# A change to a kernel

A Trainium2 kernel in raw Bass. Each change is traced through the code before it is run; then its result is given, and at the end why.

## The inputs

From the reference program:

~~~python
kernel_name = 'mk_xattn_ffn_d2_seqx_r4_1ce000'
~~~

The reference program's inputs, by name, type and shape:

~~~text
x: float32 [16, 128, 256]
ctx_1024: float32 [16, 128, 256]
L0_xattn_igate_kernel: float32 [768, 4]
L0_xattn_igate_bias: float32 [4]
L0_xattn_fgate_kernel: float32 [768, 4]
L0_xattn_fgate_bias: float32 [4]
L0_xattn_outnorm_scale: float32 [256]
L0_ffn_w_gate: float32 [768, 256]
L0_ffn_w_up: float32 [768, 256]
L0_ffn_w_down: float32 [256, 768]
L1_xattn_w_q: float32 [256, 256]
L1_xattn_b_q: float32 [256]
L1_xattn_w_k: float32 [256, 256]
L1_xattn_b_k: float32 [256]
L1_xattn_w_v: float32 [256, 256]
L1_xattn_b_v: float32 [256]
L1_xattn_w_o: float32 [256, 256]
L1_xattn_b_o: float32 [256]
L1_ffn_w_router: float32 [256, 8]
L1_ffn_wi: float32 [8, 256, 1024]
L1_ffn_wo: float32 [8, 1024, 256]
~~~

## The kernel

This version passes the check below. Parts that the changes do not touch are left out, as marked.

~~~python
from contextlib import ExitStack
import numpy as np
import concourse.bass as bass
from concourse import mybir
F32 = mybir.dt.float32
BF16 = mybir.dt.bfloat16
I32 = mybir.dt.int32
U32 = mybir.dt.uint32
I16 = mybir.dt.int16
U16 = mybir.dt.uint16
ALU = mybir.AluOpType
ACT = mybir.ActivationFunctionType
AX = mybir.AxisListType
P = 128
ROUND = 12582912.0
QMAX = 32767.0
TINY = 1e-12
EPS = 1e-5
def steps(eng, n, stages):
    deepest = max(lag for _, lag in stages)
    total = n + deepest
    first = deepest + 2
    turns = max(0, (n - first) // 2)
    if turns < 2:
        turns = 0
    def one(s):
        for fn, lag in stages:
            b = s - lag
            if 0 <= b < n:
                fn(b, b % 2, b // 2)
    last = first + 2 * turns if turns else first
    for s in range(first):
        one(s)
    if turns:
        with eng.Fori(0, turns) as i:
            for d in range(2):
                for fn, lag in stages:
                    b = first + d - lag
                    fn(2 * i + b, b % 2, i + b // 2)
    for s in range(last, total):
        one(s)
def at(t, b):
    if isinstance(b, int):
        return t[:, b]
    ap = t[:, bass.ds(b, 1)]
    return ap.squeeze(1)
def cols(b, n):
    return bass.ds(b * n, n)
def free_after(eng, sem, b, per=1):
    if isinstance(b, int) and b < 2:
        return
    eng.wait_ge(sem, (b - 1) * per)
def build(nc, A, out, STOP=99):
    x_d = A["x"].rearrange("b s d -> s b d")
    ctx_d = A["ctx_1024"].rearrange("b s d -> s b d")
    NB, S, D = A["x"].shape
    KD = D // P
    NH0 = A["L0_xattn_igate_bias"].shape[0]
    DH0 = D // NH0
    FF = A["L0_ffn_w_gate"].shape[0]
    FT = FF // P
    DH1, NH1 = 16, D // 16
    NE = A["L1_ffn_w_router"].shape[1]
# ... lines 64 to 69 left out
    SELW = P + NG * SPARE
    BLK = 32
    assert S == P and NB == 16 and D == 256
    ctx = ExitStack()
    with ctx:
        def sb(name, shape, dt=F32):
            return ctx.enter_context(nc.sbuf_tensor(name, shape, dt))
        def sem(name):
            return ctx.enter_context(nc.semaphore(name))
        RW = D + NE
        xr_d = nc.dram_tensor("token_rows", (NB * S, RW), F32, kind="Internal").ap()
        out_rows = out.rearrange("b s d -> (b s) d")
        ident = sb("ident", [P, P])
        ones = sb("ones", [P, P])
        tri = sb("tri", [P, P])
        stri = sb("stri", [P, P], BF16)
        onesb = sb("onesb", [P, P], BF16)
        cidx = sb("cidx", [P, SELW], BF16)
        ids = sb("ids", [P, NB, 2], BF16)
        pidx = sb("pidx", [P, 2], I32)
        par = sb("par", [P, 2])
        gb = sb("gb", [P, 2 * NH0])
        oscale = sb("oscale", [P, D])
        bv = sb("bv", [P, D])
        bo = sb("bo", [P, D])
        bq = sb("bq", [P, KD])
        bk = sb("bk", [P, KD])
        wgate_g = sb("wgate_g", [P, 6, 2 * NH0])
        wrt = sb("wrt", [P, KD, NE])
        wT = [sb(f"wT{n}", [P, KD, D]) for n in range(4)]
        wupT = sb("wupT", [P, KD, FF])
        wgtT = sb("wgtT", [P, KD, FF])
        wdnT = sb("wdnT", [P, FT, D])
        X = sb("X", [P, NB, D])
        XIT = sb("XIT", [P, KD * NB * S])
        KT = sb("KT", [P, KD, NB * S])
        V = sb("V", [P, NB, NH1, DH1 + 1])
        T = sb("T", [P, 2, D])
        XCT = sb("XCT", [P, 2, 4, P])
        Cu = sb("Cu", [P, 2, D])
        arena = sb("arena", [P, 2 * FT * NB * S])
        def view(o, *shape):
            n = int(np.prod(shape))
            names = "abcd"[:len(shape)]
            ap = arena[:, o:o + n]
            if len(shape) == 1:
                return ap
# ... lines 117 to 126 left out
        XL = view(0, NB, D)
        CX = view(HALF, NB, D)
        WN = view(HALF + 4096, 3, 1536)
        LN = view(HALF + 4096 + 4608, 4, KD, D)
# ... lines 131 to 142 left out
        PR = view(0, 2, NH1, P)
        PT = view(4096, 2, NH1, P)
        KM = view(8192, 2, KD, 2, P)
        QT = view(9216, 2, KD, P)
        AO = view(9728, 2, D)
# ... lines 148 to 151 left out
        YG = view(7984, 3, D)
        SEL = view(8752, 2 * NB * SELW // 2).bitcast(BF16).rearrange("p (u b c) -> p u b c", u=2, b=NB)
        XR = view(12160, NB, RW)
        WI = view(16384, 2, KD, NF)
        WO = view(20480, 2, NFT, D)
# ... lines 157 to 184 left out
        rm = sb("rm", [P, 2, NH1])
        rs = sb("rs", [P, 2, NH1])
        LG = XR[:, :, D:]
# ... lines 188 to 191 left out
        token = sb("token", [P, NE, 3], U32)
        RT = [XIT[:, 256 * n:256 * n + 256] for n in range(5)]
        OH, pos, tmp = (RT[n].rearrange("p (k b e) -> p k b e", k=TOPK, b=NB) for n in (0, 1, 2))
        tot, inc = (RT[n].rearrange("p (g e k t) -> p g e k t", g=NG, e=NE, k=TOPK) for n in (3, 4))
# ... lines 196 to 204 left out
        ids_f = XIT[:, 2560:2560 + 2 * NB].rearrange("p (b c) -> p b c", b=NB)
# ... lines 206 to 208 left out
        ps = [pA[:, i, :] for i in range(4)] + [pB[:, i, :] for i in range(2)] + [pC[:, i, :] for i in range(2)]
# ... lines 210 to 226 left out
        def W_b(b):
            return WN[:, :, :].rearrange("p m (k c) -> p (m k) c", c=BLK)[:, cols(b, WB), :]
        def S_b(t, b):
            return t[:, :, :].rearrange("p m k -> p (m k)")[:, cols(b, WB)]
        def H_b(b):
            return H[:, cols(b, NH0), :].rearrange("p h d -> p (h d)")
        def F_b(t, b):
            return t[:, :, cols(b, P)]
        @block.sync
        def _(sp):
            def bcast(dst, src):
                sp.dma_start(dst, src.partition_broadcast(P)).then_inc(s["small_in"], 16)
            def late(dst, src):
                sp.dma_start(dst, src.partition_broadcast(P)).then_inc(s["late_in"], 16)
            def quarter(dst, src, q, name):
                sp.dma_start(dst[:, 4 * q:4 * q + 4, :], src[:, 4 * q:4 * q + 4, :]).then_inc(s[name], 16)
# ... lines 243 to 245 left out
            sp.dma_start(gk[:, :, 0:NH0], A["L0_xattn_igate_kernel"].rearrange("(k p) h -> p k h", p=P)).then_inc(s["small_in"], 16)
            sp.dma_start(gk[:, :, NH0:], A["L0_xattn_fgate_kernel"].rearrange("(k p) h -> p k h", p=P)).then_inc(s["small_in"], 16)
# ... lines 248 to 253 left out
            sp.dma_start(WN[:, 0, :].rearrange("p (t d) -> p t d", t=FT), A["L0_ffn_w_up"].rearrange("(t p) d -> p t d", p=P)).then_inc(s["wbig_in"], 16)
            sp.dma_start(WN[:, 1, :].rearrange("p (t d) -> p t d", t=FT), A["L0_ffn_w_gate"].rearrange("(t p) d -> p t d", p=P)).then_inc(s["wbig_in"], 16)
            sp.dma_start(WN[:, 2, :].rearrange("p (t d) -> p t d", t=KD), A["L0_ffn_w_down"].rearrange("(t p) d -> p t d", p=P)).then_inc(s["wbig_in"], 16)
# ... lines 257 to 259 left out
            sp.dma_start(bk[:, :], A["L1_xattn_b_k"].rearrange("(k p) -> p k", p=P), allow_slow_non_contiguous=True).then_inc(s["late_in"], 16)
            sp.dma_start(bq[:, :], A["L1_xattn_b_q"].rearrange("(k p) -> p k", p=P), allow_slow_non_contiguous=True).then_inc(s["late_in"], 16)
            sp.dma_start(wrt[:, :, :], A["L1_ffn_w_router"].rearrange("(k p) e -> p k e", p=P)).then_inc(s["late_in"], 16)
            for n, nme in ((1, "k"), (2, "v"), (0, "q"), (3, "o")):
                sp.dma_start(LN[:, n], A[f"L1_xattn_w_{nme}"].rearrange("(k p) d -> p k d", p=P)).then_inc(s[f"w{nme}_in"], 16)
            if STOP <= 1:
                sp.wait_ge(s["dump"], 1)
                sp.dma_start(out.rearrange("b s d -> s b d"), X[:, :, :]).then_inc(s["out_done"], 16)
                sp.wait_ge(s["out_done"], 16)
                return
            def ctx_again(b, u, h):
                if isinstance(b, int) and b < 2:
                    sp.wait_ge(s["tr2_done"], NB)
                free_after(sp, s["tr4_done"], b)
                sp.dma_start(Cu[:, u, :], at(ctx_d, b)).then_inc(s[f"ctx_in{u}"], 16)
            steps(sp, NB, [(ctx_again, 0)])
            if STOP <= 3:
                sp.wait_ge(s["dump"], 1)
                sp.dma_start(out.rearrange("b s d -> s b d"), X[:, :, :]).then_inc(s["out_done"], 16)
                sp.wait_ge(s["out_done"], 16)
                return
            def weights_in(e, u, h):
                if isinstance(e, int) and e < 2:
                    sp.wait_ge(s["gm_ready"], 4)
                free_after(sp, s["h_done"], e, NFT)
                sp.dma_start(WI[:, u], A["L1_ffn_wi"][bass.ds(e, 1)].squeeze(0).rearrange("(k p) f -> p k f", p=P)).then_inc(s[f"wi_in{u}"], 16)
            def weights_out(e, u, h):
                free_after(sp, s["ec_done"], e, 3)
                sp.dma_start(WO[:, u], A["L1_ffn_wo"][bass.ds(e, 1)].squeeze(0).rearrange("(k p) f -> p k f", p=P)).then_inc(s[f"wo_in{u}"], 16)
            weights_in(0, 0, 0)
            weights_out(0, 0, 0)
            weights_in(1, 1, 0)
            weights_out(1, 1, 0)
            for q in range(XQ):
                sp.wait_ge(s["x3_ready"], 4 * q + 4)
                sp.dma_start(out.rearrange("b s d -> s b d")[:, 4 * q:4 * q + 4, :], X[:, 4 * q:4 * q + 4, :]).then_inc(s["x3_out"], 16)
            xr = xr_d.rearrange("(b p) d -> p b d", p=P)
            for q in range(XQ):
                sp.wait_ge(s["xr_ready"], 4 * q + 4)
                sp.dma_start(xr[:, 4 * q:4 * q + 4, 0:D], XR[:, 4 * q:4 * q + 4, 0:D]).then_inc(s["xr_out"], 16)
            sp.wait_ge(s["probs"], 1)
            sp.dma_start(xr[:, :, D:], LG[:, :, :]).then_inc(s["xr_out"], 16)
            def both(e, u, h):
                if isinstance(e, int) and e < 2:
                    return
                weights_in(e, u, h)
                weights_out(e, u, h)
            steps(sp, NE, [(both, 0)])
            sp.wait_ge(s["rows_out"], 16 * 3 * NE)
            sp.wait_ge(s["x3_out"], 16 * XQ)
        @block.gpsimd
        def _(pool):
            link = chain(pool, "pool_chain")
            nc.gpsimd.memset(ones[:, :], 1.0)
            nc.gpsimd.memset(onesb[:, :], 1.0)
            nc.gpsimd.memset(zT[:, :], 0.0)
            nc.gpsimd.memset(V[:, :, :, DH1:], 1.0)
            nc.gpsimd.memset(VU[:, :, :, DH0:], 1.0)
            link(nc.gpsimd.memset(ident[:, :], 0.0))
            nc.gpsimd.affine_select(out=ident[:, :], in_=ident[:, :], compare_op=ALU.not_equal, fill=1.0,
                                    base=0, pattern=[[-1, P]], channel_multiplier=1)
            nc.gpsimd.affine_select(out=tri[:, :], in_=ones[:, :], compare_op=ALU.is_ge, fill=0.0,
                                    base=0, pattern=[[1, P]], channel_multiplier=-1)
            nc.gpsimd.affine_select(out=stri[:, :], in_=onesb[:, :], compare_op=ALU.is_gt, fill=0.0,
                                    base=0, pattern=[[1, P]], channel_multiplier=-1)
            nc.gpsimd.iota(pidx[:, 0:1], pattern=[[0, 1]], base=0, channel_multiplier=1).then_inc(s["consts"], 1)
            def w_scale(b, u, h):
                pool.wait_ge(s["w_step"], 5 * b + 5)
                nc.gpsimd.tensor_tensor(W_b(b), W_b(b), S_b(wsc, b).unsqueeze(2).broadcast_to([P, WB, BLK]), ALU.mult).then_inc(s["w_q"], 1)
            steps(pool, NB, [(w_scale, 0)])
            def causal(b, u, h):
                pool.wait_ge(s["c_ready"], b + 1)
                nc.gpsimd.tensor_tensor(HC[:, u], HC[:, u], tri[:, :].unsqueeze(1).broadcast_to([P, NH0, P]), ALU.mult).then_inc(s["c_masked"], 1)
            def copy_v(b, u, h):
                free_after(pool, s["av_done"], b)
                c = at(CX, b).rearrange("p (h d) -> p h d", h=NH0)
                nc.gpsimd.tensor_tensor(VU[:, u, :, 0:DH0], c, ones[:, 0:DH0].unsqueeze(1).broadcast_to([P, NH0, DH0]), ALU.mult).then_inc(s["v_copied"], 1)
            pool.wait_ge(s["c_in"], 16 * XQ)
            steps(pool, NB, [(copy_v, 0), (causal, 0)])
# ... lines 339 to 343 left out
            steps(pool, NB, [(h_scale, 0)])
            if STOP <= 1:
                return
            def v_bias(b, u, h):
                pool.wait_ge(s["kv_copied"], b + 1)
                v = at(V, b)[:, :, 0:DH1]
                nc.gpsimd.tensor_tensor(v, v, bv[:, :].rearrange("p (h d) -> p h d", h=NH1), ALU.add).then_inc(s["v_biased"], 1)
            steps(pool, NB, [(v_bias, 0)])
            if STOP <= 2:
                return
            def split_keys(b, u, h):
# ... lines 355 to 357 left out
                for r in range(2):
                    last = nc.gpsimd.tensor_tensor(KM[:, u, :, r, :], KT[:, :, cols(b, P)], par[:, r:r + 1].unsqueeze(2).broadcast_to([P, KD, P]), ALU.mult)
                last.then_inc(s["km_ready"], 1)
            def add_bo(b, u, h):
                pool.wait_ge(s["xn3"], b + 1)
                nc.gpsimd.tensor_tensor(at(X, b), at(X, b), bo[:, :], ALU.add).then_inc(s["bo_added"], 1)
            steps(pool, NB, [(split_keys, 0), (add_bo, 0)])
            if STOP <= 3:
                return
            nc.gpsimd.iota(rank8[:, :, :], pattern=[[0, NB], [-1, NE]], base=NE, channel_multiplier=0,
                           allow_small_or_imprecise_dtypes=True)
            nc.gpsimd.iota(cidx_f, pattern=[[1, SELW]], base=1, channel_multiplier=0, allow_small_or_imprecise_dtypes=True)
            nc.gpsimd.iota(ids_f[:, :, 0], pattern=[[P, NB]], base=-NB * P, channel_multiplier=0, allow_small_or_imprecise_dtypes=True)
            nc.gpsimd.iota(ids_f[:, :, 1], pattern=[[0, NB]], base=0, channel_multiplier=1, allow_small_or_imprecise_dtypes=True)
# ... lines 372 to 374 left out
            link(nc.gpsimd.iota(segm[:, :], pattern=[[0, NG * NE], [1, TOPK * TG]], base=0,
                                channel_multiplier=0, allow_small_or_imprecise_dtypes=True))
            nc.gpsimd.tensor_scalar(segm[:, :], segm[:, :], 1.0, None, ALU.min).then_inc(s["tables"], 1)
            def indirect(e, c, dram, sbuf, gather):
                n = P if c < 2 else ROWS - 2 * P
                where = bass.IndirectOffsetOnAxis(ap=token[0:n, e, c:c + 1], axis=0)
# ... lines 381 to 387 left out
            for t in range(NE + 3):
                if t < NE:
# ... lines 390 to 405 left out
        def _(act):
# ... lines 407 to 412 left out
            def copy_t(b, u, h):
                act.wait_ge(s["tr_done"], b + 1)
                free_after(act, s["g_done"], b)
                nc.scalar.activation(XCT[:, u], ps[u][:, :].rearrange("p (k n) -> p k n", k=4), ACT.Copy).then_inc(s["xct_ready"], 1)
            steps(act, NB, [(copy_t, 0)])
# ... lines 418 to 429 left out
            def copy_u(b, u, h):
                act.wait_ge(s["av_done"], b + 1)
                nc.scalar.activation(at(HU, b), pC[:, u, 0:NH0 * (DH0 + 1)].rearrange("p (h d) -> p h d", h=NH0), ACT.Copy).then_inc(s["u_copied"], 1)
            steps(act, NB, [(decay, 0), (copy_u, 2)])
            rsqrt(1, NB * NH0)
            act.wait_ge(s["head_stat"], 1)
            def head_norm(b, u, h):
                for n in range(NH0 - 1):
                    r = H[:, cols(b * NH0 + n, 1), :].squeeze(1)
                    last = nc.scalar.activation(r, r, ACT.Identity, scale=rstd[:, cols(b * NH0 + n, 1)], bias=s2[:, cols(b * NH0 + n, 1)])
                last.then_inc(s["h_normed"], 1)
            steps(act, NB, [(head_norm, 0)])
            rsqrt(2, NB)
            for n in range(13):
# ... lines 444 to 449 left out
                nc.scalar.activation(dst, ps[2 + n % 2][:, :].rearrange("p (k c) -> p k c", k=2), ACT.Copy).then_inc(s["wtr_copied"], 1)
            if STOP <= 1:
                return
            def copy_x(b, u, h):
                act.wait_ge(s["tr3_done"], b + 1)
                nc.scalar.activation(XITv[:, :, cols(b, P)], ps[u][:, 0:2 * P].rearrange("p (k n) -> p k n", k=2), ACT.Copy).then_inc(s["xit_ready"], 1)
            def evacuate(dst, name, c, f):
                act.wait_ge(s[f"{name}_done"], c * FT + f + 1)
                nc.scalar.activation(dst[:, f, cols(c, 512)], ps[2 + f][:, :], ACT.Copy).then_inc(s[f"{name}_out"], 1)
# ... lines 459 to 470 left out
            def g_to_int(b, u):
                free_after(act, s["gs_done"], b)
                nc.scalar.activation(GI[:, u], F_b(G, b), ACT.Copy, scale=sc[:, 7:8]).then_inc(s["g_int"], 1)
            def up_chunk(c):
                for f in range(FT):
# ... lines 476 to 488 left out
                    nc.scalar.activation(SI[:, u], SG[:, u], ACT.Copy, scale=65536.0).then_inc(s["sig_int"], 1)
# ... lines 490 to 497 left out
            def up_int(b, u, h):
                free_after(act, s["prod"], b)
                nc.scalar.activation(UI[:, u], F_b(U, b), ACT.Copy, scale=sc[:, 6:7]).then_inc(s["u_int"], 1)
            def copy_c4(b, u, h):
                act.wait_ge(s["tr4_done"], b + 1)
                free_after(act, s["kv_done"], b)
                nc.scalar.activation(XCT[:, u, 2:4], ps[u][:, 0:2 * P].rearrange("p (k n) -> p k n", k=2), ACT.Copy).then_inc(s["xct4_ready"], 1)
            def keys_values(b, u, h):
                act.wait_ge(s["kv_done"], b + 1)
                for k in range(KD):
                    nc.scalar.activation(KT[:, k, cols(b, P)], ps[2 + u][:, k * P:(k + 1) * P], ACT.Identity, bias=bk[:, k:k + 1])
                nc.scalar.activation(at(V, b)[:, :, 0:DH1], ps[2 + u][:, 2 * P:4 * P].rearrange("p (h d) -> p h d", h=NH1), ACT.Copy).then_inc(s["kv_copied"], 1)
            act.wait_ge(s["late_in"], 16 * 6)
            steps(act, NB, [(copy_c4, 0), (up_int, 0), (keys_values, 1)])
# ... lines 512 to 514 left out
            def xt_copy(b, u, h):
                act.wait_ge(s["c_tr"], b + 1)
                free_after(act, s["c_q"], b)
                nc.scalar.activation(XCT[:, u, 0:2], ps[4][:, 0:2 * P].rearrange("p (k n) -> p k n", k=2), ACT.Copy).then_inc(s["c_xt"], 1)
# ... lines 519 to 527 left out
            def pt_copy(b, u, groups):
                for g in groups:
                    act.wait_ge(s["pt_tr"], b * 4 + g + 1)
                    nc.scalar.activation(PT[:, u, 4 * g:4 * g + 4, :], pC[:, g % 2, :].rearrange("p (k n) -> p k n", k=4), ACT.Copy).then_inc(s["pt_ready"], 1)
            def pt_first(b, u, h):
                free_after(act, s["pv_done"], b)
                pt_copy(b, u, (0, 1))
            def pt_rest(b, u, h):
                pt_copy(b, u, (2, 3))
            def at_copy(b, u, h):
                act.wait_ge(s["a_tr"], b + 1)
                free_after(act, s["o_done"], b)
                nc.scalar.activation(AT[:, u], ps[4][:, 0:2 * P].rearrange("p (k n) -> p k n", k=2), ACT.Copy).then_inc(s["at_ready"], 1)
            steps(act, NB, [(exps, 2), (xt_copy, 0), (q_out, 0), (pt_first, 2), (at_copy, 3), (pt_rest, 2)])
            rsqrt(4, NB)
            if STOP <= 3:
                return
            def xt4(b, u, h):
                act.wait_ge(s["d_tr"], b + 1)
                free_after(act, s["d_lg"], b)
                nc.scalar.activation(XCT[:, u, 0:2], ps[u][:, 0:2 * P].rearrange("p (k n) -> p k n", k=2), ACT.Copy).then_inc(s["d_xt"], 1)
            steps(act, NB, [(xt4, 0)])
            act.wait_ge(s["lg_sub"], 1)
            nc.scalar.activation(LG[:, :, :], LG[:, :, :], ACT.Exp).then_inc(s["lg_exp"], 1)
            def xet(e, u, h):
                act.wait_ge(s["xe_tr"], e + 1)
                free_after(act, s["h_done"], e, NFT)
                for k in range(KD):
                    last = nc.scalar.activation(XET[:, u, k, :], ps[k][:, 0:ROWS], ACT.Copy)
                last.then_inc(s["xet_ready"], 1)
            def relu(e, u, h):
                free_after(act, s["ec_done"], e, 3)
                for f in range(NFT):
                    act.wait_ge(s["h_done"], e * NFT + f + 1)
                    nc.scalar.activation(HT[:, u, f, :], ps[2 + f % 2][:, 0:ROWS], ACT.Relu).then_inc(s["h_relu"], 1)
            steps(act, NE, [(relu, 1), (xet, 0)])
        @block.vector
        def _(dve):
# ... lines 566 to 582 left out
            def normed(dst, b):
                return V_.tensor_scalar(dst, at(X, b), mean[:, cols(b, 1)], rstd[:, cols(b, 1)], ALU.subtract, ALU.mult)
# ... lines 585 to 593 left out
            moments(0, NB, D)
# ... lines 595 to 597 left out
            def norm1(b, u, h):
                free_after(dve, s["tr_done"], b)
                V_.tensor_copy(Cu[:, u, :], at(CX, b))
                normed(T[:, u, :], b).then_inc(s["xln_ready"], 1)
            def w_block(b, u, h):
# ... lines 603 to 611 left out
                V_.tensor_tensor(w, w, in_.unsqueeze(2).broadcast_to([P, WB, BLK]), ALU.mult).then_inc(s["w_step"], 1)
                dve.wait_ge(s["w_step"], 5 * b + 4)
                V_.tensor_scalar(w, w, ROUND, -ROUND, ALU.add, ALU.add).then_inc(s["w_step"], 1)
            steps(dve, NB, [(norm1, 0), (w_block, 4)])
            dve.wait_ge(s["g_done"], NB)
            V_.tensor_tensor(GA[:, :, :], ps[6][:, 0:NB * 2 * NH0].rearrange("p (b g) -> p b g", b=NB), gb[:, :].unsqueeze(1).broadcast_to([P, NB, 2 * NH0]),
# ... lines 618 to 635 left out
            def norm2(b, u, h):
# ... lines 637 to 639 left out
                V_.tensor_copy(MAu[:, u, :], at(AG, b))
                V_.tensor_copy(Cu[:, u, :], at(CX, b))
                normed(T[:, u, :], b).then_inc(s["xln2_ready"], 1)
            def copy_c(b, u, h):
# ... lines 644 to 647 left out
                V_.tensor_scalar(XCT[:, u, 0:2], ps[u][:, 0:2 * P].rearrange("p (k n) -> p k n", k=2), 0.125, None, ALU.mult)
                V_.tensor_copy(XCT[:, u, 2:4], ps[u][:, 2 * P:4 * P].rearrange("p (k n) -> p k n", k=2)).then_inc(s["c_copied"], 1)
# ... lines 650 to 655 left out
            def finish(b, u, h):
                dve.wait_ge(s["u_copied"], b + 1)
                d = den[:, u]
                rowsum = at(HU, b)[:, :, DH0]
                V_.scalar_tensor_tensor(out=d[:, 0], in0=rowsum, scalar=-1.0, in1=rowsum, op0=ALU.mult, op1=ALU.max).then_inc(s["fin"], 1)
                dve.wait_ge(s["fin"], 5 * b + 1)
                V_.tensor_tensor(d[:, 1], d[:, 0], at(nm, b), ALU.max).then_inc(s["fin"], 1)
# ... lines 663 to 667 left out
                V_.tensor_tensor(H[:, cols(b, NH0), :], at(HU, b)[:, :, 0:DH0], d[:, 1].unsqueeze(2).broadcast_to([P, NH0, DH0]), ALU.mult).then_inc(s["fin"], 1)
            def head_stats(b, u, h):
                dve.wait_ge(s["fin"], 5 * b + 5)
                for n in range(NH0):
                    last = V_.bn_stats(ST[:, cols(b * NH0 + n, 1), :].squeeze(1), H[:, cols(b * NH0 + n, 1), :].squeeze(1))
                last.then_inc(s["hst"], 1)
            dve.wait_ge(s["fgate_act"], 2)
            steps(dve, NB, [(copy_c, 1), (norm2, 0), (weigh, 2), (finish, 4), (head_stats, 5)])
# ... lines 676 to 678 left out
            def last_head(b, u, h):
                r = H[:, cols(b * NH0 + NH0 - 1, 1), :].squeeze(1)
                V_.tensor_scalar(r, r, mean[:, cols(b * NH0 + NH0 - 1, 1)], rstd[:, cols(b * NH0 + NH0 - 1, 1)], ALU.subtract, ALU.mult).then_inc(s["last_normed"], 1)
            def add_heads(b, u, h):
                dve.wait_ge(s["h_scaled"], b + 1)
                V_.tensor_tensor(at(X, b), at(X, b), H_b(b), ALU.add).then_inc(s["x1_ready"], 1)
            def stats2(b, u, h):
                dve.wait_ge(s["x1_ready"], b + 1)
                V_.bn_stats(at(ST, b), at(X, b)).then_inc(s["row_stats"], 1)
            steps(dve, NB, [(last_head, 0), (add_heads, 2), (stats2, 3)])
            dve.wait_ge(s["row_stats"], NB)
            moments(2, NB, D)
            if STOP <= 1:
                V_.tensor_copy(T[:, 0, 0:1], X[:, 0, 0:1]).then_inc(s["dump"], 1)
                return
            def global_max(k, n):
                dve.wait_ge(s["gmT"], k + 1)
                link(V_.tensor_reduce(gr[0:n, 1:2], ps[5 if k == 3 else 0][0:n, 0:P], AX.X, ALU.max))
                V_.tensor_scalar(gd[0:n, 0:n], ident[0:n, 0:n], gr[0:n, 1:2], None, ALU.mult).then_inc(s["gr_ready"], 1)
                dve.wait_ge(s["gm_all"], k + 1)
            def xl(b, u, h):
                normed(at(XL, b), b).then_inc(s["xl_ready"], 1)
            def xl_max(b, u, h):
                dve.wait_ge(s["xl_ready"], b + 1)
                V_.tensor_reduce(am[:, 0, cols(b, 1)], at(XL, b), AX.X, ALU.max, apply_absolute_value=True).then_inc(s["xl_max"], 1)
            steps(dve, NB, [(xl, 0), (xl_max, 1)])
# ... lines 705 to 709 left out
            def x_int(b, u):
                V_.tensor_scalar(at(XL, b), at(XL, b), sc[:, 1:2], ROUND, ALU.mult, ALU.add).then_inc(s["offset"], 1)
                dve.wait_ge(s["offset"], b + 1)
                free_after(dve, s["tr3_done"], b)
                V_.tensor_scalar(T[:, u, :], at(XL, b), -ROUND, QMAX, ALU.add, ALU.min).then_inc(s["xi_ready"], 1)
            def piece_max(t, name, c, f):
                dve.wait_ge(s[f"{name}_out"], c * FT + f + 1)
                V_.tensor_reduce(am[:, 0 if name == "gate" else 1, cols(c * FT + f, 1)], t[:, f, cols(c, 512)], AX.X, ALU.max,
# ... lines 718 to 740 left out
            def gs_max(b):
                dve.wait_ge(s["gs_done"], b + 1)
                V_.tensor_reduce(am[:, 0, cols(b, 1)], F_b(G, b), AX.XY, ALU.max, apply_absolute_value=True).then_inc(s["gs_max"], 1)
# ... lines 744 to 775 left out
            def product_max(b, u, h):
                dve.wait_ge(s["prod"], b + 1)
                V_.tensor_reduce(am[:, 0, cols(b, 1)], F_b(U, b), AX.XY, ALU.max, apply_absolute_value=True).then_inc(s["prod_max"], 1)
            steps(dve, NB, [(g2_int, 0), (product_max, 2), (product, 1)])
# ... lines 780 to 792 left out
            def residual(b, u, h):
                dve.wait_ge(s["down_done"], b + 1)
                V_.scalar_tensor_tensor(out=at(X, b), in0=ps[6 + u][:, 0:D], scalar=sc[:, 18:19], in1=at(X, b), op0=ALU.mult, op1=ALU.add).then_inc(s["x2_ready"], 1)
            def stats3(b, u, h):
                dve.wait_ge(s["x2_ready"], b + 1)
                V_.bn_stats(at(ST, b), at(X, b)).then_inc(s["row_stats"], 1)
            steps(dve, NB, [(o_int, 0), (residual, 1), (stats3, 2)])
            dve.wait_ge(s["row_stats"], 2 * NB)
            V_.tensor_scalar(bq[:, :], bq[:, :], 0.25, None, ALU.mult)
            moments(3, NB, D)
            if STOP <= 2:
                V_.tensor_copy(T[:, 0, 0:1], X[:, 0, 0:1]).then_inc(s["dump"], 1)
                return
            def add_attn(b, u, h):
                dve.wait_ge(s["o_done"], b + 1)
                dve.wait_ge(s["bo_added"], b + 1)
                V_.tensor_tensor(at(X, b), ps[4][:, 2 * P:4 * P], at(X, b), ALU.add).then_inc(s["x3_ready"], 1)
            def stats4(b, u, h):
                dve.wait_ge(s["x3_ready"], b + 1)
                V_.bn_stats(at(ST, b), at(X, b)).then_inc(s["row_stats"], 1)
            def norm3(b, u, h):
                free_after(dve, s["c_tr"], b)
                normed(T[:, u, :], b).then_inc(s["xn3"], 1)
            def attn_out(b, u, h):
                dve.wait_ge(s["pv_done"], b + 1)
                o = ps[5][:, 0:NH1 * (DH1 + 1)].rearrange("p (h d) -> p h d", h=NH1)
                V_.reciprocal(rs[:, u, :], o[:, :, DH1]).then_inc(s["rs_ready"], 1)
                dve.wait_ge(s["rs_ready"], b + 1)
                free_after(dve, s["a_tr"], b)
                V_.tensor_tensor(AO[:, u, :].rearrange("p (h d) -> p h d", h=NH1), o[:, :, 0:DH1],
                                 rs[:, u, :].unsqueeze(2).broadcast_to([P, NH1, DH1]), ALU.mult).then_inc(s["ao_ready"], 1)
            def softmax(b, u, h):
                dve.wait_ge(s["scores"], b + 1)
                sco = pA[:, :, :].rearrange("p j (k n) -> p (j k) n", n=P)
                V_.tensor_reduce(rm[:, u, :], sco, AX.X, ALU.max).then_inc(s["rm_ready"], 1)
                dve.wait_ge(s["rm_ready"], b + 1)
                free_after(dve, s["pv_done"], b)
                V_.tensor_tensor(PR[:, u], sco, rm[:, u, :].unsqueeze(2).broadcast_to([P, NH1, P]), ALU.subtract).then_inc(s["s_sub"], 1)
            steps(dve, NB, [(softmax, 2), (add_attn, 4), (attn_out, 3), (norm3, 0), (stats4, 4)])
            dve.wait_ge(s["row_stats"], 3 * NB)
            moments(4, NB, D)
            if STOP <= 3:
                V_.tensor_copy(T[:, 0, 0:1], X[:, 0, 0:1]).then_inc(s["dump"], 1)
                return
            def norm4(b, u, h):
                free_after(dve, s["d_tr"], b)
                normed(T[:, u, :], b).then_inc(s["xn4"], 1)
                normed(at(XR, b)[:, 0:D], b).then_inc(s["xr_ready"], 1)
            steps(dve, NB, [(norm4, 0)])
            dve.wait_ge(s["tables"], 1)
            V_.tensor_copy(cidx[:, :], cidx_f)
            V_.tensor_copy(ids[:, :, :], ids_f)
            dve.wait_ge(s["d_lg"], NB)
            logits = ps[2][:, 0:NB * NE].rearrange("p (b e) -> p b e", b=NB)
            def per_e(ap):
                return ap.unsqueeze(2).broadcast_to([P, NB, NE])
            link(V_.tensor_reduce(r1[:, :], logits, AX.X, ALU.max))
            V_.tensor_tensor(LG[:, :, :], logits, per_e(r1[:, :]), ALU.subtract).then_inc(s["lg_sub"], 1)
            dve.wait_ge(s["lg_exp"], 1)
            link(V_.tensor_reduce(r1[:, :], LG[:, :, :], AX.X, ALU.add))
            link(V_.reciprocal(r1[:, :], r1[:, :]))
            V_.tensor_tensor(LW[:, :, :], LG[:, :, :], per_e(r1[:, :]), ALU.mult)
            V_.tensor_tensor(LG[:, :, :], LG[:, :, :], per_e(r1[:, :]), ALU.mult).then_inc(s["probs"], 1)
            dve.wait_ge(s["probs"], 1)
# ... lines 857 to 866 left out
            for g in range(NG):
                for k in range(TOPK):
                    last = V_.tensor_copy(tot[:, g, :, k, :], ps[5][:, 0:TOPK * NB * NE].rearrange("p (k g t e) -> p k g e t", k=TOPK, g=NG, t=TG)[:, k, g])
# ... lines 870 to 874 left out
            for g in range(NG):
                for k in range(TOPK):
                    last = V_.tensor_tensor(pos[:, k, g * TG:(g + 1) * TG, :],
                                            ps[4][:, 0:TOPK * NB * NE].rearrange("p (k g t e) -> p k g t e", k=TOPK, g=NG, t=TG)[:, k, g],
# ... lines 879 to 887 left out
            def select(e, u, h):
                free_after(dve, s["id_done"], e)
                V_.tensor_tensor(SEL[:, u], placeb[:, :, cols(e, 1)].broadcast_to([P, NB, SELW]),
                                 cidx[:, :].unsqueeze(1).broadcast_to([P, NB, SELW]), ALU.is_equal).then_inc(s["sel_ready"], 1)
            def number(e, u, h):
# ... lines 893 to 898 left out
                for n, c, c1 in chunks:
                    last = V_.tensor_scalar(token[0:n, cols(e, 1), c:c1].squeeze(1), num[0:n, u, c:c1], float(NB * S), None, ALU.add)
                last.then_inc(s["token_ready"], 1)
            def gate_column(e, u, h):
                dve.wait_ge(s[f"xe_in{u}"], 48 * (h + 1))
                free_after(dve, s["y_ready"], e, 3)
                V_.tensor_copy(gcol[:, u, :], XE[:, u, :, bass.ds(D + e, 1)].squeeze(2)).then_inc(s["gcol_ready"], 1)
            def add_rows(e, u, h):
                dve.wait_ge(s["yg_in"], 48 * (e + 1))
                dve.wait_ge(s["gcol_ready"], e + 1)
                for c in range(3):
                    n = P if c < 2 else ROWS - 2 * P
                    dve.wait_ge(s["ec_done"], e * 3 + c + 1)
                    V_.scalar_tensor_tensor(out=YG[0:n, c, :], in0=ps[4 + c][0:n, 0:D], scalar=gcol[0:n, u, c:c + 1], in1=YG[0:n, c, :],
                                            op0=ALU.mult, op1=ALU.add).then_inc(s["y_ready"], 1)
            steps(dve, NE, [(number, 1), (select, 0), (add_rows, 4), (gate_column, 2)])
        @block.tensor
        def _(pe):
            mm, tr = nc.tensor.matmul, nc.tensor.transpose
            pe.wait_ge(s["consts"], 1)
            def ctx_cols(u, k):
                return Cu[:, u, k * P:(k + 1) * P]
            def turn(b, u, h):
                pe.wait_ge(s["xln_ready"], b + 1)
                free_after(pe, s["xct_ready"], b)
                for k in range(KD):
                    tr(ps[u][:, k * P:(k + 1) * P], T[:, u, k * P:(k + 1) * P], ident[:, :])
                for k in range(KD):
                    last = tr(ps[u][:, (2 + k) * P:(3 + k) * P], ctx_cols(u, k), ident[:, :])
                last.then_inc(s["tr_done"], 1)
            def gates(b, u, h):
                pe.wait_ge(s["xct_ready"], b + 1)
                for k in range(4):
                    last = mm(ps[6][:, cols(b, 2 * NH0)], XCT[:, u, k, :], wgate_g[:, k, :], start=(k == 0), stop=(k == 3))
                last.then_inc(s["g_done"], 1)
            pe.wait_ge(s["gw_ready"], 1)
            steps(pe, NB, [(turn, 0), (gates, 1)])
            pe.wait_ge(s["fgate_dve"], 2)
            mm(ps[7][:, 256:256 + NB * NH0], tri[:, :], lf[:, :, :].rearrange("p b h -> p (b h)"), start=True, stop=True).then_inc(s["fgate_pe"], 1)
            pe.wait_ge(s["fgate_dve"], 3)
            tr(ps[7][0:NB * NH0, 0:P], Acol[:, :, :].rearrange("p b h -> p (b h)"), ident[:, :]).then_inc(s["fgate_pe"], 1)
            pe.wait_ge(s["fgate_dve"], 4)
            tr(ps[7][:, P:P + NB * NH0], mT[:, :], ident[0:NB * NH0, 0:NB * NH0]).then_inc(s["fgate_pe"], 1)
            def turn2(b, u, h):
                pe.wait_ge(s["xln2_ready"], b + 1)
                free_after(pe, s["c_copied"], b)
                for k in range(KD):
                    tr(ps[u][:, k * P:(k + 1) * P], T[:, u, k * P:(k + 1) * P], ident[:, :])
                for k in range(KD):
                    last = tr(ps[u][:, (2 + k) * P:(3 + k) * P], ctx_cols(u, k), ident[:, :])
                last.then_inc(s["tr2_done"], 1)
            def spread_max(b, u, h):
                free_after(pe, s["decay"], b)
                for n in range(NH0):
                    last = tr(ps[2 + u][:, n * P:(n + 1) * P], MAu[:, u, n:n + 1].broadcast_to([P, P]), ident[:, :])
                last.then_inc(s["mb_done"], 1)
            def scores0(b, u, h):
# ... lines 956 to 958 left out
                for n in range(NH0):
                    r = DH0 * (n % 2)
                    last = mm(pB[:, n % 2, (n // 2) * P:(n // 2 + 1) * P], XCT[r:r + DH0, u, 2 + n // 2, :], XCT[r:r + DH0, u, n // 2, :], start=True, stop=True)
                last.then_inc(s["qk_done"], 1)
            def values0(b, u, h):
# ... lines 964 to 969 left out
                for n in range(NH0):
                    last = mm(pC[:, u, n * w:(n + 1) * w], HC[:, u, 2 * (n % 2) + n // 2, :], VU[:, u, n, :], start=True, stop=True)
                last.then_inc(s["av_done"], 1)
            steps(pe, NB, [(turn2, 0), (spread_max, 0), (scores0, 1), (values0, 2)])
            pe.wait_ge(s["decay"], NB)
            pe.wait_ge(s["w_q"], NB)
            for n in range(13):
# ... lines 977 to 980 left out
                for k in range(2):
                    for c in range(2):
                        if n < 6:
                            src = WN[:, n // 3, (2 * (n % 3) + c) * D + k * P:(2 * (n % 3) + c) * D + (k + 1) * P]
# ... lines 985 to 988 left out
                        last = tr(ps[2 + n % 2][:, (2 * k + c) * P:(2 * k + c + 1) * P], src, ident[:, :])
# ... lines 990 to 992 left out
            def whole_max(k, n):
                pe.wait_ge(s["gm_ready"], k + 1)
                bank = ps[5 if k == 3 else 0]
                tr(bank[0:n, 0:P], gm[:, 0:n], ident[:, :]).then_inc(s["gmT"], 1)
                pe.wait_ge(s["gr_ready"], k + 1)
                mm(bank[:, 256:256 + n], ones[0:n, :], gd[0:n, 0:n], start=True, stop=True).then_inc(s["gm_all"], 1)
# ... lines 999 to 1001 left out
            def turn3(b, u):
                pe.wait_ge(s["xi_ready"], b + 1)
                free_after(pe, s["xit_ready"], b)
                for k in range(KD):
                    last = tr(ps[u][:, k * P:(k + 1) * P], T[:, u, k * P:(k + 1) * P], ident[:, :])
                last.then_inc(s["tr3_done"], 1)
            def product(w, name, c, f):
                for k in range(KD):
                    last = mm(ps[2 + f][:, :], w[:, k, f * P:(f + 1) * P], XITv[:, k, cols(c, 512)], start=(k == 0), stop=(k == KD - 1))
# ... lines 1011 to 1037 left out
            def turn4(b, u, h):
# ... lines 1039 to 1042 left out
                for k in range(KD):
                    last = tr(ps[u][:, k * P:(k + 1) * P], ctx_cols(u, k), ident[:, :])
                last.then_inc(s["tr4_done"], 1)
            def project(b, u, h):
                pe.wait_ge(s["xct4_ready"], b + 1)
                free_after(pe, s["kv_copied"], b)
                for e in range(KD):
                    for k in range(KD):
                        mm(ps[2 + u][:, e * P:(e + 1) * P], wT[1][:, k, e * P:(e + 1) * P], XCT[:, u, 2 + k, :], start=(k == 0), stop=(k == KD - 1))
                for k in range(KD):
                    last = mm(ps[2 + u][:, 2 * P:4 * P], XCT[:, u, 2 + k, :], wT[2][:, k, :], start=(k == 0), stop=(k == KD - 1))
                last.then_inc(s["kv_done"], 1)
            pe.wait_ge(s["up_out"], 4 * FT)
            steps(pe, NB, [(turn4, 0), (project, 1)])
            whole_max(3, 1)
            def down(b, u, h):
                pe.wait_ge(s["oi_ready"], b + 1)
                free_after(pe, s["x2_ready"], b)
                for f in range(FT):
                    last = mm(ps[6 + u][:, 0:D], OT[:, u, f, :], wdnT[:, f, :], start=(f == 0), stop=(f == FT - 1))
                last.then_inc(s["down_done"], 1)
            steps(pe, NB, [(down, 0)])
            if STOP <= 2:
                return
            def c_turn(b, u, h):
# ... lines 1068 to 1073 left out
                for k in range(KD):
                    last = tr(ps[4][:, k * P:(k + 1) * P], T[:, u, k * P:(k + 1) * P], ident[:, :])
                last.then_inc(s["c_tr"], 1)
            def c_query(b, u, h):
                pe.wait_ge(s["c_xt"], b + 1)
                for e in range(KD):
                    for k in range(KD):
                        last = mm(ps[4][:, (2 + e) * P:(3 + e) * P], wT[0][:, k, e * P:(e + 1) * P], XCT[:, u, k, :], start=(k == 0), stop=(k == KD - 1))
                last.then_inc(s["c_q"], 1)
            def c_scores(b, u, e):
                for j in range(4):
                    last = mm(ps[j][:, 2 * e * P:(2 * e + 2) * P], QT[32 * j:32 * j + 32, u, e, :],
                              KM[32 * j:32 * j + 32, u, e, :, :].rearrange("p r n -> p (r n)"), start=True, stop=True)
                return last
            def scores_first(b, u, h):
# ... lines 1089 to 1093 left out
            def scores_rest(b, u, h):
                c_scores(b, u, 1).then_inc(s["scores"], 1)
            def turn_group(b, u, g):
                if not (isinstance(b, int) and 4 * b + g < 2):
                    pe.wait_ge(s["pt_ready"], 4 * b + g - 1)
                for n in range(4):
                    last = tr(pC[:, g % 2, n * P:(n + 1) * P], PR[:, u, 4 * g + n, :], ident[:, :])
                last.then_inc(s["pt_tr"], 1)
            def value_group(b, u, g):
                w = DH1 + 1
                pe.wait_ge(s["pt_ready"], 4 * b + g + 1)
                for n in range(4):
                    head = 8 * (n // 2) + 2 * g + n % 2
                    last = mm(ps[5][:, head * w:(head + 1) * w], PT[:, u, 4 * g + n, :], at(V, b)[:, head, :], start=True, stop=True)
                return last
            def values_first(b, u, h):
                pe.wait_ge(s["p_ready"], b + 1)
                turn_group(b, u, 0)
                turn_group(b, u, 1)
                if not (isinstance(b, int) and b < 1):
                    pe.wait_ge(s["ao_ready"], b)
                value_group(b, u, 0)
            def values_rest(b, u, h):
                turn_group(b, u, 2)
                value_group(b, u, 1)
# ... lines 1119 to 1121 left out
            def a_turn(b, u, h):
                pe.wait_ge(s["ao_ready"], b + 1)
                if isinstance(b, int) and b + 3 >= NB:
                    pe.wait_ge(s["x3_ready"], b)
                else:
                    pe.wait_ge(s["qt_ready"], b + 4)
                for k in range(KD):
                    last = tr(ps[4][:, k * P:(k + 1) * P], AO[:, u, k * P:(k + 1) * P], ident[:, :])
                last.then_inc(s["a_tr"], 1)
            def a_out(b, u, h):
                pe.wait_ge(s["at_ready"], b + 1)
# ... lines 1133 to 1139 stand in the diff
                pe.wait_ge(s["xn4"], b + 1)
                free_after(pe, s["d_xt"], b)
                for k in range(KD):
                    last = tr(ps[u][:, k * P:(k + 1) * P], T[:, u, k * P:(k + 1) * P], ident[:, :])
                last.then_inc(s["d_tr"], 1)
            def d_logits(b, u, h):
                pe.wait_ge(s["d_xt"], b + 1)
                for k in range(KD):
                    last = mm(ps[2][:, cols(b, NE)], XCT[:, u, k, :], wrt[:, k, :], start=(k == 0), stop=(k == KD - 1))
                last.then_inc(s["d_lg"], 1)
            steps(pe, NB, [(d_turn, 0), (d_logits, 1)])
            pe.wait_ge(s["oh_ready"], 1)
            mm(ps[4][:, 0:TOPK * NB * NE], stri[:, :], OHb[:, :], start=True, stop=True)
            mm(ps[5][:, 0:TOPK * NB * NE], onesb[:, :], OHb[:, :], start=True, stop=True).then_inc(s["cnt_done"], 1)
            def e_tokens(e, u, h):
                pe.wait_ge(s["sel_ready"], e + 1)
                if not (isinstance(e, int) and e < 1):
                    pe.wait_ge(s["token_ready"], e)
                for c, tiles in ((0, range(TG)), (1, range(TG, NB)), (2, range(NB))):
                    n = P if c < 2 else ROWS - 2 * P
                    for b in tiles:
                        last = mm(ps[7][0:n, 2 * c:2 * c + 2], SEL[:, u, b, 0:P] if c < 2 else SEL[:, u, b, P:], ids[:, b, :],
                                  start=(b == tiles[0]), stop=(b == tiles[-1]))
                last.then_inc(s["id_done"], 1)
            def e_turn(e, u, h):
                pe.wait_ge(s[f"xe_in{u}"], (h + 1) * 48)
                if not (isinstance(e, int) and e < 1):
                    pe.wait_ge(s["xet_ready"], e)
                for k in range(KD):
                    for c in range(3):
                        n = P if c < 2 else ROWS - 2 * P
                        last = tr(ps[k][:, c * P:c * P + n], XE[0:n, u, c, k * P:(k + 1) * P], ident[0:n, 0:n])
                last.then_inc(s["xe_tr"], 1)
            def e_hidden(e, u, h):
                pe.wait_ge(s["xet_ready"], e + 1)
                pe.wait_ge(s[f"wi_in{u}"], (h + 1) * 16)
                for f in range(NFT):
                    if not (isinstance(e, int) and e * NFT + f < 2):
                        pe.wait_ge(s["h_relu"], e * NFT + f - 1)
                    for k in range(KD):
                        last = mm(ps[2 + f % 2][:, 0:ROWS], WI[:, u, k, f * P:(f + 1) * P], XET[:, u, k, :], start=(k == 0), stop=(k == KD - 1))
                    last.then_inc(s["h_done"], 1)
            def e_out(e, u, h):
# ... lines 1183 to 1186 left out
                for c in range(3):
                    n = P if c < 2 else ROWS - 2 * P
                    for f in range(NFT):
                        last = mm(ps[4 + c][0:n, 0:D], HT[:, u, f, c * P:c * P + n], WO[:, u, f, :], start=(f == 0), stop=(f == NFT - 1))
                    last.then_inc(s["ec_done"], 1)
            steps(pe, NE, [(e_hidden, 2), (e_turn, 1), (e_tokens, 0), (e_out, 3)])
# ... lines 1193 to 1212 left out
~~~

## The check

Each version is built for the chip and then run in the instruction-level simulator with its race detector on. The run must end, and the outputs must be finite and agree with the reference within bounds. A version can fail by a data race, a semaphore race, a deadlock, NaN or inf, wrong values, a read of memory that it has not written, or a refusal by the build. The simulator fills memory that was never written with NaN and refuses most reads of bytes that still belong to an earlier tile.

## Change 1, to the kernel above

~~~diff
--- before.py
+++ after.py
@@ -1133,7 +1133,7 @@
                 for k in range(KD):
                     last = mm(ps[4][:, 2 * P:4 * P], AT[:, u, k, :], wT[3][:, k, :], start=(k == 0), stop=(k == KD - 1))
                 last.then_inc(s["o_done"], 1)
-            steps(pe, NB, [(scores_first, 1), (c_turn, 0), (scores_rest, 1), (c_query, 0), (values_first, 2), (a_turn, 3), (values_rest, 2), (a_out, 3)])
+            steps(pe, NB, [(c_turn, 0), (values_first, 2), (c_query, 0), (values_rest, 2), (a_turn, 3), (scores_first, 1), (a_out, 3), (scores_rest, 1)])
             if STOP <= 3:
                 return
             def d_turn(b, u, h):
~~~

### Trace

1. The diff has one hunk, and it touches one line: the `steps(pe, NB, ...)` call of the attention phase. Lags are unchanged.
   - Old order in a step s: `scores_first`(s-1), `c_turn`(s), `scores_rest`(s-1), `c_query`(s), `values_first`(s-2), `a_turn`(s-3), `values_rest`(s-2), `a_out`(s-3).
   - New order: `c_turn`(s), `values_first`(s-2), `c_query`(s), `values_rest`(s-2), `a_turn`(s-3), `scores_first`(s-1), `a_out`(s-3), `scores_rest`(s-1).
   - Involved are `ps[0..3]`, `ps[4]`, `ps[5]`, `pC`, and the semaphores `c_tr`, `c_q`, `pt_tr`, `pt_ready`, `a_tr`, `scores`, `pv_done`, `o_done`. No operand or shape changes.

2. The partner orders stay as they were. Scalar engine: `(exps, 2), (xt_copy, 0), (q_out, 0), (pt_first, 2), (at_copy, 3), (pt_rest, 2)`. Vector engine: `(softmax, 2), (add_attn, 4), (attn_out, 3), (norm3, 0), (stats4, 4)`. The Trainium skill's PSUM page says the ScalarE and VectorE queues are strict FIFO, and matmuls start and complete in program order. A wait at the head of any of these streams therefore holds everything behind it.

3. Step 0: the tensor engine runs `c_turn`(0), then `c_query`(0). `c_query` waits `c_xt` ≥ 1, from `xt_copy`(0), which waits `c_tr` ≥ 1. The chain goes forward. Extra waits of `c_turn` sit in left-out lines 1068-1073.

4. Step 1: `c_turn`(1), `c_query`(1), then `scores_first`(0), `scores_rest`(0). `scores` reaches 1. Does moving the scores behind `c_query`(1) starve anyone? The vector engine's `softmax`(0) belongs to its step 2 and waits `scores` ≥ 1. Its `norm3`(1) comes in its step 1, before that `softmax`, so `xn3` reaches 2 without the scores. This is clear.

5. Step 2, tensor engine: `c_turn`(2) needs `xn3` ≥ 3. `norm3`(2) follows `softmax`(0) on the vector engine, and `scores` = 1 lets that run. `c_tr` reaches 3. Next comes `values_first`(0): `pe.wait_ge(s["p_ready"], b + 1)`, that is 1, produced in the probabilities path by `exps`(0), whose body is left out. `turn_group(0, 0, 0)` and `turn_group(0, 0, 1)` skip their waits since 4b+g < 2, so `pt_tr` reaches 2.

6. `values_first`(0) then skips the `ao_ready` wait, since b < 1, and enters `value_group(0, 0, 0)`: `pe.wait_ge(s["pt_ready"], 4 * b + g + 1)`, that is `pt_ready` ≥ 1. Who supplies it? Only `pt_copy`, called by `pt_first`(0) on the scalar engine in its step 2.

7. What stands before `pt_first`(0) there? `exps`(0), `xt_copy`(2), `q_out`(2). `xt_copy`(2) waits `c_tr` ≥ 3, which is met, and `free_after(act, s["c_q"], b)`, that is `c_q` ≥ 1, also met. It raises `c_xt` to 3. `q_out`(2) is the consumer of `c_query`(2): its body is in left-out lines 519-527, but its role is fixed by the printed ones. `c_query` writes `ps[4][:, (2 + e) * P:...]` and signals `c_q`; `a_turn` relies on `qt_ready` ≥ b+4 before reusing that bank. So `q_out`(2) must await `c_q` ≥ 3.

8. `c_q` ≥ 3 comes from `c_query`(2), which the new list places after `values_first`(0). `c_q` stands at 2 from steps 0 and 1. The tensor engine stands in `value_group`(0) for `pt_ready` ≥ 1; the scalar engine stands in `q_out`(2) for `c_q` ≥ 3. Each waits on an instruction queued behind the other's wait. In the old list `c_query`(2) preceded `values_first`(0), which broke this loop.

9. A second loop lies in step 3. `values_rest`(1) now precedes `a_turn`(0). On the scalar engine `at_copy`(0), which waits `a_tr` ≥ 1, precedes `pt_rest`(1), the only source of groups 2 and 3. `attn_out` reads all 16 heads, so the left-out tail of `values_rest` (lines 1119-1121) must consume those groups, and `pt_ready` ≥ 7 would never arrive. The step 2 loop is met first.

10. Bank 4 sharing: `a_turn`(s-3) still follows `c_query`(s), and its `qt_ready` wait remains, so no race appears ahead of the stall. The loop of step 8 depends on no timing; it occurs on every schedule. The forecast is a hang in step 2 of the attention phase.

Verdict before the run: it deadlocks (chance of passing: 3 in 100).

### Result

The version deadlocked.

~~~text
DeadlockException: Deadlock detected!
simulate(): machine quiescent with 46 timeline(s) still parked — deadlock:
  core 0 I-115: parked on SemWait { wait: SyncWait { sync_type: semaphore, id: 123, ant_name: Some("x3_ready"), wait_mode: sem_ge_imm, wait_value: Some(4), wait_reg: None }, receive_overhead_ns: 0 }
  core 0 I-1507: parked on SemWait { wait: SyncWait { sync_type: semaphore, id: 187, ant_name: Some("c_q"), wait_mode: sem_ge_imm, wait_value: Some(3), wait_reg: None }, receive_overhead_ns: 4 }
  core 0 I-3732: parked on SemWait { wait: SyncWait { sync_type: semaphore, id: 143, ant_name: Some("scores"), wait_mode: sem_ge_imm, wait_value: Some(2), wait_reg: None }, receive_overhead_ns: 7 }
  core 0 I-4969: parked on SemWait { wait: SyncWait { sync_type: semaphore, id: 194, ant_name: Some("pt_ready"), wait_mode: sem_ge_imm, wait_value: Some(1), wait_reg: None }, receive_overhead_ns: 29 }
[cut]
~~~

## Trying a fix

Step 8 found the loop: I-1507 is the scalar engine at `c_q` ≥ 3, I-4969 the tensor engine at `pt_ready` ≥ 1. `c_query` must precede `values_first`, and `a_turn` precede `values_rest` (step 9). `c_turn` needs the `qt_ready` guard that moved `scores_first` likely gave.

~~~diff
--- before.py
+++ after.py
@@ -1072,4 +1072,6 @@
                 else:
                     pe.wait_ge(s["x3_ready"], b - 3)
+                if not (isinstance(b, int) and b < 1):
+                    pe.wait_ge(s["qt_ready"], b)
                 for k in range(KD):
                     last = tr(ps[4][:, k * P:(k + 1) * P], T[:, u, k * P:(k + 1) * P], ident[:, :])
@@ -1134,5 +1136,5 @@
                     last = mm(ps[4][:, 2 * P:4 * P], AT[:, u, k, :], wT[3][:, k, :], start=(k == 0), stop=(k == KD - 1))
                 last.then_inc(s["o_done"], 1)
-            steps(pe, NB, [(c_turn, 0), (values_first, 2), (c_query, 0), (values_rest, 2), (a_turn, 3), (scores_first, 1), (a_out, 3), (scores_rest, 1)])
+            steps(pe, NB, [(c_turn, 0), (c_query, 0), (values_first, 2), (a_turn, 3), (values_rest, 2), (scores_first, 1), (a_out, 3), (scores_rest, 1)])
             if STOP <= 3:
                 return
~~~

`q_out` can now finish before `pt_first`, and `at_copy` gets its `a_tr` before `pt_rest`, so both loops open. Scores stay late, one step ahead of `softmax`. The added wait asks only for the previous step's query copy, which `c_query` already fed, and keeps it off bank 4 during the transpose. The risk is a left-out wait in `scores_first`, `c_turn` or `q_out` that relied on the old place of the scores. Chance of passing: 85 in 100.

The patched version passed the check.

The pass shows that with the two pairs put back the order does not stall, while both score stages stay late (the patched version was not run on a chip). The second pair was not tested alone. It gives up `values_first` ahead of `c_query` and `values_rest` ahead of `a_turn`. The `qt_ready` guard guesses at left-out lines and was not tested alone. "`c_turn` needs" it is too wide: from b = 4 on, `a_turn`(b-4) has already waited for `qt_ready` ≥ b.

## Why change 1 failed

A run of a stage may stand before a run of another in one in-order stream only if nothing it waits for is queued, on the partner engine, behind a wait for that run of the other or a later one. Before the change `c_query` preceded `values_first`, and `a_turn` preceded `values_rest`. The rule comes from the printed order and waits, with the Trainium skill's PSUM page: ScalarE is strict FIFO and matmuls complete in program order. Pulling LDWEIGHTS ahead completes no `c_query` matmul, so a chip would hang too (not run).

The trace in hindsight. Step 8 decided the case, and it holds.

Step 7 inferred the wait of `q_out`(2) from left-out lines, and the message confirms it. `xt_copy`(4) would also ask for `c_q` ≥ 3, but it first needs `c_tr` ≥ 5, and only three `c_turn` had run.

Step 9 rests on the left-out tail of `values_rest`. That second loop was not reached and stays likely, not run. The patched version does not have it, because `a_turn` again precedes `values_rest`.

Step 10 finds no race on bank 4 from the waits of `a_turn` alone, which is too little. In step 1 no `a_turn` has run, and `c_turn`(1) writes bank 4 before any printed wait for `q_out`(0), which reads it. Whether the two could meet there rests on left-out lines; the run reported only the deadlock.

To carry over. When the stage list of one in-order engine is reordered, take each wait of a stage moved earlier and list what precedes its producer on the other engine's queue. If a predecessor there needs a stage now queued later on the first engine, the two wait for ever.
